# A change to a kernel

A Trainium2 kernel in raw Bass. Each change is traced through the code before it is run; then its result is given, and at the end why.

## The inputs

From the reference program:

~~~python
kernel_name = 'mk_hybrid_d1_jaxref_r8_55ced4'
~~~

The reference program's inputs, by name, type and shape:

~~~text
L0_attn_a_x: float32 [8, 256, 256]
L0_attn_a_nu_log: float32 [32]
L0_attn_a_theta_log: float32 [32]
L0_attn_a_B_re: float32 [32, 256]
L0_attn_a_B_im: float32 [32, 256]
L0_attn_a_C_re: float32 [256, 32]
L0_attn_a_C_im: float32 [256, 32]
L0_attn_a_D: float32 [256]
L0_attn_b_Wq: float32 [256, 256]
L0_attn_b_bq: float32 [256]
L0_attn_b_Wk: float32 [256, 256]
L0_attn_b_bk: float32 [256]
L0_attn_b_Wv: float32 [256, 256]
L0_attn_b_bv: float32 [256]
L0_attn_b_Wo: float32 [256, 256]
L0_attn_b_bo: float32 [256]
L0_ffn_W_up: float32 [1024, 256]
L0_ffn_W_gate: float32 [1024, 256]
L0_ffn_W_down: float32 [256, 1024]
~~~

## The kernel

This version passes the check below. Parts that the changes do not touch are left out, as marked.

~~~python
import concourse.bass as bass
from concourse import mybir
from contextlib import ExitStack
def hybrid_block_kernel(nc, x, nu, theta, b_maps, c_maps, dvec,
                        wq, bq, wk, bk, wv, bv, wo, bo, w_up, w_gate, w_down, out):
    F32, F16, BF16, I32 = mybir.dt.float32, mybir.dt.float16, mybir.dt.bfloat16, mybir.dt.int32
    ALU, ACT, AX = mybir.AluOpType, mybir.ActivationFunctionType, mybir.AxisListType
    P = 128
    B, T, D = x.shape
    TT = T // P
    KD = D // P
    FE = w_up.shape[1]
    NE = FE // P
    H = 16
    HD = D // H
    HT = P // HD
    NST = c_maps.shape[0] // 4
    HG = 4
    NG = H // HG
    SLOT = HG * T + HG * P
    CR = 6 * HD
    LN_EPS, Q_EPS = 1e-5, 1e-8
    UP = 2.0 ** 11
    KHID = 0.25 / (UP * UP)
    NEG = -1.0e30
    ROUND = 12582912.0
    ROUND16 = 192.0
    TWO_PI = 6.283185
    BF16_ONES = 1.0 + 0x3F80 * 2.0 ** -23
    Q_PART = (0, 1, 2, 0, 0, 1)
    K_PART = (0, 1, 0, 1, 2, 0)
    NORM_SCALE = (1.0, UP, 1.0, UP)
    ctx = ExitStack()
    with ctx:
        def sb(name, shape, dt):
            return ctx.enter_context(nc.sbuf_tensor(name, shape, dt))
        def sem(name):
            return ctx.enter_context(nc.semaphore(name))
# ... lines 39 to 80 left out
        x2b = sb("x2b", [P, TT, D], F32)
        x3 = sb("x3", [P, TT, D], F32)
        x4 = sb("x4", [P, TT, D], F32)
        xd = sb("xd", [P, TT, D], F32)
# ... lines 85 to 92 left out
        rec = sb("rec", [P, 4, T], F32)
# ... lines 94 to 104 left out
        v_s = sb("v_s", [P, TT, H, 2 * HD], F32)
# ... lines 106 to 121 left out
        ffn_ps = [ctx.enter_context(nc.psum_tensor(f"ffn_ps{n}", [P, 2, T], F32)) for n in range(3)]
        att_ps = ctx.enter_context(nc.psum_tensor("att_ps", [P, 3, 512], F32))
        att_side = ctx.enter_context(nc.psum_tensor("att_side", [P, 512], F32))
        ffn_side = ctx.enter_context(nc.psum_tensor("ffn_side", [P, 512], F32))
# ... lines 126 to 174 left out
        s_v = sem("v_done")
# ... lines 176 to 188 left out
        s_msk = sem("masked")
# ... lines 190 to 193 left out
        s_on = sem("heads_normalised")
        s_oT = sem("attention_ready")
        s_xbo = sem("bias_added")
        s_wo = sem("wo_done")
# ... lines 198 to 204 left out
        def head(g, slot):
            return g // 2 * (H // 2) + 2 * slot + g % 2
        N2 = 2 * NG
        ST = 16 * (len(Q_PART) + len(K_PART))
# ... lines 209 to 221 left out
        def settled(eng):
            eng.nop(nofuse=True)
# ... lines 224 to 264 left out
            def store(q):
                sp.wait_ge(s_res[1], q + 1)
                sp.dma_start(o_v[q], x4[:, :, :]).then_inc(s_out, 16)
            def first_trip():
                load_x(2)
                sp.wait_ge(s_ones, 1)
                sp.wait_ge(s_quant[1], NE // 2)
                sp.dma_start(k_st[1][CR:CR + 3], k_even[CR:CR + 3]).then_inc(s_odd, 16)
                first_stacks()
# ... lines 274 to 277 left out
            def trip(b, odd, load=True):
                if load:
                    load_x(b + 3)
                max_rows(b, odd)
                sp.wait_ge(s_lt, b * N2)
                settled(sp)
                stacks(b + 1, 1 - odd)
                store(b - 1)
                sp.wait_ge(s_out, b * 16)
                settled(sp)
            def last_trip(b, odd):
                max_rows(b, odd)
                store(b - 1)
                sp.wait_ge(s_out, b * 16)
# ... lines 292 to 305 left out
        def _(pool):
            g = nc.gpsimd
            n = [0]
            def link(ins):
                n[0] += 1
                ins.then_inc(s_pprep, 1)
                pool.wait_ge(s_pprep, n[0])
            g.iota(steps_i[:, :], pattern=[[1, T]], base=0, channel_multiplier=0)
            g.memset(expo[:, 0:1], -0.5)
# ... lines 315 to 319 left out
            def norm_rstd(n_, q):
                pool.wait_ge(s_mv[n_], q + 1)
                settled(pool)
                g.tensor_scalar(vs[:, n_], mv[:, n_, :, 1], LN_EPS, NORM_SCALE[n_] ** -2,
                                ALU.add, ALU.mult).then_inc(s_vs[n_], 1)
                pool.wait_ge(s_vs[n_], q + 1)
                g.tensor_tensor(rstd[:, n_], vs[:, n_], expo[:, 0:1].to_broadcast([P, TT]),
                                ALU.pow).then_inc(s_rstd[n_], 1)
            def skip_scale(q):
                for t in range(TT):
                    pool.wait_ge(s_h[0], q * TT + t + 1)
                    g.tensor_tensor(xd[:, t], h[0][:, t], d_b[:, :], ALU.mult).then_inc(s_dh, 1)
            def skip_add(q):
                for t in range(TT):
                    pool.wait_ge(s_dh, q * TT + t + 1)
                    g.tensor_tensor(xd[:, t], xd[:, t], xin[:, t], ALU.add).then_inc(s_xd, 1)
            def skip(q, apart=False):
                skip_scale(q)
                if apart:
                    pool.wait_ge(s_rec, q * 2 + 2)
                skip_add(q)
            def hidden_low(f, q, u):
                pool.wait_ge(s_hhi[f], q * (NE // 2) + u + 1)
                g.tensor_tensor(hid_lo[:, 2 * u:2 * u + 2], hid[:, u % 2], hid_hi[:, 2 * u:2 * u + 2],
                                ALU.subtract).then_inc(s_hlo[f], 1)
            def add_bias(q, first):
                pool.wait_ge(s_res[0], q + 1)
                if not first:
                    pool.wait_ge(s_x3, q)
                for t in range(TT):
                    ins = g.tensor_tensor(x2b[:, t], x2[:, t], bo_b[:, :], ALU.add)
                ins.then_inc(s_xbo, 1)
            def mask(q, k):
                v = pexp[:, k % 2]
                for m, blocks in enumerate((v[:, 0:HG * T].rearrange("p (h q) -> p h q", h=HG)[:, :, 0:P],
                                            v[:, HG * T:SLOT].rearrange("p (h q) -> p h q", h=HG))):
                    pool.wait_ge(s_exp, q * N2 + 2 * k + m + 1)
                    settled(pool)
                    g.affine_select(out=blocks, in_=blocks, compare_op=ALU.is_ge, fill=0.0, base=0,
                                    pattern=[[0, HG], [1, P]], channel_multiplier=-1).then_inc(s_msk, 1)
            g.memset(ones[:, :], 1.0)
            g.memset(ident_b[:, :], 0.0)
            link(g.memset(causal[:, :], 0.0))
            g.affine_select(out=ident_b[:, :], in_=ident_b[:, :], compare_op=ALU.not_equal, fill=1.0, base=0,
                            pattern=[[-1, P]], channel_multiplier=1)
            g.affine_select(out=causal[:, :], in_=causal[:, :], compare_op=ALU.is_ge, fill=NEG, base=0,
                            pattern=[[-1, P]], channel_multiplier=1).then_inc(s_const, 1)
            g.memset(v_s[:, :, :, :], 1.0).then_inc(s_const, 1)
            pool.wait_ge(s_omg, 1)
            g.tensor_tensor(col[:, 5:6], col[:, 4:5], expo[:, 1:2], ALU.pow).then_inc(s_gam, 1)
            norm_rstd(0, 0)
            pool.wait_ge(s_maps, 16 * len(maps))
            skip(0, apart=True)
            norm_rstd(1, 0)
            def first_trip():
                hidden_low(0, 0, 0)
                norm_rstd(0, 1)
                for u in range(1, NE // 2):
                    hidden_low(0, 0, u)
                skip_scale(1)
                pool.wait_ge(s_rec, 3)
                skip_add(1)
                norm_rstd(2, 0)
                norm_rstd(1, 1)
                pool.wait_ge(s_first, 8)
                add_bias(0, first=True)
                hidden_low(0, 1, 0)
                norm_rstd(0, 2)
                skip_scale(2)
            def second_trip():
                for u in range(1, NE // 2):
                    hidden_low(0, 1, u)
                pool.wait_ge(s_rec, 6)
                skip_add(2)
                norm_rstd(2, 1)
                norm_rstd(1, 2)
                mask(0, 0)
                mask(0, 1)
                norm_rstd(0, 3)
                mask(0, 2)
                mask(0, 3)
                skip(3)
                hidden_low(0, 2, 0)
            def trip(b, rec=True, load=True):
                norm_rstd(3, b - 1)
                hidden_low(0, b + 1, 1)
                add_bias(b, first=False)
                hidden_low(0, b + 1, 2)
                hidden_low(0, b + 1, 3)
                norm_rstd(2, b + 1)
                if rec:
                    norm_rstd(1, b + 2)
                hidden_low(1, b - 1, 0)
                mask(b, 0)
                hidden_low(1, b - 1, 1)
                mask(b, 1)
                mask(b, 2)
                mask(b, 3)
                if load:
                    norm_rstd(0, b + 3)
                hidden_low(1, b - 1, 2)
                hidden_low(1, b - 1, 3)
                if load:
                    skip(b + 3)
                if rec:
                    hidden_low(0, b + 2, 0)
            def last_trip(b):
                norm_rstd(3, b - 1)
                add_bias(b, first=False)
                hidden_low(1, b - 1, 0)
                mask(b, 0)
                mask(b, 1)
                hidden_low(1, b - 1, 1)
                mask(b, 2)
                mask(b, 3)
                hidden_low(1, b - 1, 2)
                hidden_low(1, b - 1, 3)
            first_trip()
            second_trip()
            with nc.gpsimd.Fori(1, B - 3) as b:
                trip(b)
            trip(B - 3, load=False)
            trip(B - 2, load=False, rec=False)
            last_trip(B - 1)
            norm_rstd(3, B - 1)
            for u in range(NE // 2 - 1):
                hidden_low(1, B - 1, u)
        @block.scalar
        def _(act):
            a = nc.scalar
            def copy_hT(n, q, src=None):
                act.wait_ge(s_tr[n], q + 1)
                dst = hT[n] if n in hT else hT_hi[n]
                src = side[n] if src is None else src
                a.copy(dst[:, :, :], src[:, :].rearrange("p (k t) -> p k t", k=KD)).then_inc(s_hi[n], 1)
            def tanh(f, q, u):
                act.wait_ge(s_ug[f], q * NE + 2 * u + 1)
                if u >= 2:
                    act.wait_ge(s_up1[f], q * (NE // 2) + u - 1)
                a.activation(th[:, u % 2], ffn_ps[2 * u % 3][:, :], ACT.Tanh,
                             scale=k_tanh[:, 0:1]).then_inc(s_th[f], 1)
            def high(f, q, u):
                act.wait_ge(s_hid[f], q * (NE // 2) + u + 1)
                a.copy(hid_hi[:, 2 * u:2 * u + 2], hid[:, u % 2]).then_inc(s_hhi[f], 1)
            def swiglu(f, q, us):
                for u in us:
                    tanh(f, q, u)
                    if u:
                        high(f, q, u - 1)
            def biased(q, m):
                act.wait_ge(s_qk, q * 2 + m + 1)
                for t in range(KD):
                    ins = a.activation(qk[:, m * KD + t], att_ps[:, m, t * T:(t + 1) * T], ACT.Identity,
                                       bias=(bq4, bk_c)[m][:, t:t + 1], scale=(HD ** -0.5, 1.0)[m])
                ins.then_inc(s_qkb, 1)
            def max_turned(q):
                act.wait_ge(s_mt, q + 1)
                a.copy(nmax_t[:, :], att_side[0:3 * H, 0:P].bitcast(BF16)).then_inc(s_ms, 1)
            def exp(q, k):
                if k >= 2:
                    act.wait_ge(s_pv, q * NG + k - 1)
                for m, (c0, c1, src) in enumerate((
                        (0, HG * T, att_ps[:, 0:2, :].rearrange("p a b -> p (a b)")),
                        (HG * T, SLOT, att_ps[:, 2, :]))):
                    act.wait_ge(s_lt, q * N2 + 2 * k + m + 1)
                    a.activation(pexp[:, k % 2, c0:c1], src, ACT.Exp).then_inc(s_exp, 1)
            def copy_heads(q):
                act.wait_ge(s_pv, q * NG + 2)
                a.copy(uT[:, :], att_side[:, :]).then_inc(s_uc, 1)
            act.wait_ge(s_nu, 32)
            a.activation(col[:, 0:1], nu_c[:, :], ACT.Exp)
            a.activation(col[:, 1:2], th_c[:, :], ACT.Exp).then_inc(s_theta, 1)
            act.wait_ge(s_mag, 1)
            a.activation(col[:, 3:4], col[:, 2:3], ACT.Exp).then_inc(s_theta, 1)
            act.wait_ge(s_theta, 2)
            a.activation(col[:, 14:15], col[:, 3:4], ACT.Sin)
            copy_hT(0, 0)
            act.wait_ge(s_phase, 1)
            a.activation(sin_t[:, :], turn[:, 0], ACT.Sin, scale=TWO_PI)
            act.wait_ge(s_phase, 2)
            a.activation(cos_t[:, :], turn[:, 1], ACT.Sin, scale=TWO_PI).then_inc(s_sin, 1)
            def magnitudes(m):
                act.wait_ge(s_wf[m], 16)
                a.activation(absw[m], w_f[m][:, :], ACT.Abs, accum_out=wsum[:, m:m + 1]).then_inc(s_abs, 1)
            def sign(m, u):
                c = FE // 2
                a.activation(signs[m][:, u * c:(u + 1) * c], w_f[m][:, u * c:(u + 1) * c],
                             ACT.Sign).then_inc(s_sgn[m], 1)
            magnitudes(0)
            a.activation(signs[0], w_f[0][:, :], ACT.Sign).then_inc(s_sgn[0], 1)
            magnitudes(1)
            a.activation(signs[1], w_f[1][:, :], ACT.Sign).then_inc(s_sgn[1], 1)
            magnitudes(2)
            copy_hT(1, 0)
            act.wait_ge(s_tab, 1)
            a.activation(col[:, 13:14], k_tanh[:, 0:1], ACT.Tanh)
            sign(2, 0)
            sign(2, 1)
            def first_trip():
                tanh(0, 0, 0)
                sign(2, 2)
                sign(2, 3)
                tanh(0, 0, 1)
                high(0, 0, 0)
                tanh(0, 0, 2)
                high(0, 0, 1)
                tanh(0, 0, 3)
                high(0, 0, 2)
                copy_hT(0, 1)
                high(0, 0, 3)
                act.wait_ge(s_w, 16 * len(att_weights))
                a.activation(bq4[:, :], bq_c[:, :], ACT.Copy, scale=HD ** -0.5).then_inc(s_bq, 1)
                act.wait_ge(s_bq, 1)
                copy_hT(2, 0)
                biased(0, 0)
                biased(0, 1)
                copy_hT(1, 1)
                tanh(0, 1, 0)
                tanh(0, 1, 1)
                high(0, 1, 0)
# ... lines 540 to 559 left out
            def trip(b, rec=True):
                if rec:
                    copy_hT(0, b + 2)
                tanh(0, b + 1, 2)
                high(0, b + 1, 1)
                tanh(0, b + 1, 3)
                copy_hT(3, b - 1)
                high(0, b + 1, 2)
                high(0, b + 1, 3)
                act.wait_ge(s_dn[0], b + 2)
                tanh(1, b - 1, 0)
                copy_hT(2, b + 1)
                tanh(1, b - 1, 1)
                max_turned(b)
                biased(b + 1, 0)
                high(1, b - 1, 0)
                biased(b + 1, 1)
                if rec:
                    copy_hT(1, b + 2)
                exp(b, 0)
                tanh(1, b - 1, 2)
                high(1, b - 1, 1)
                exp(b, 1)
                tanh(1, b - 1, 3)
                exp(b, 2)
                high(1, b - 1, 2)
                copy_heads(b)
                exp(b, 3)
                high(1, b - 1, 3)
                if rec:
                    tanh(0, b + 2, 0)
                    tanh(0, b + 2, 1)
                    act.wait_ge(s_dn[1], b)
                    high(0, b + 2, 0)
            def last_trip(b):
                copy_hT(3, b - 1)
                max_turned(b)
                tanh(1, b - 1, 0)
                tanh(1, b - 1, 1)
                exp(b, 0)
                exp(b, 1)
                tanh(1, b - 1, 2)
                exp(b, 2)
                exp(b, 3)
                tanh(1, b - 1, 3)
# ... lines 605 to 614 left out
        def _(dve):
# ... lines 616 to 621 left out
            def moments(m, q, src):
                for t in range(TT):
                    ins = v.bn_stats(stats[:, m, t], src[:, t])
                ins.then_inc(s_st0[m], 1)
                dve.wait_ge(s_st0[m], q + 1)
                settled(dve)
                for t in range(TT):
                    ins = v.bn_aggr(mv[:, m, t], stats[:, m, t])
                ins.then_inc(s_mv[m], 1)
            def normalise(m, q, src):
                dve.wait_ge(s_rstd[m], q + 1)
                for t in range(TT):
                    v.tensor_scalar(h[m][:, t], src[:, t], mv[:, m, t, 0:1], rstd[:, m, t:t + 1],
                                          ALU.subtract, ALU.mult).then_inc(s_h[m], 1)
            def low(m, q, src=None):
                dve.wait_ge(s_hi[m], q + 1)
                src = side[m] if src is None else src
                v.tensor_tensor(hT_lo[m][:, :, :], src[:, :].rearrange("p (k t) -> p k t", k=KD),
                                hT_hi[m][:, :, :], ALU.subtract).then_inc(s_lo[m], 1)
            def states(q):
                dve.wait_ge(s_bu, q + 1)
                lo, hi = slice(0, 2 * NST), slice(2 * NST, P)
                v.scalar_tensor_tensor(rec[lo, 0], att_side[lo, 0:T], col[lo, 5:6], cos_t[lo, :], ALU.mult, ALU.mult)
                v.scalar_tensor_tensor(rec[lo, 1], att_side[hi, 0:T], col[lo, 12:13], sin_t[lo, :], ALU.mult,
                                       ALU.mult).then_inc(s_rot, 1)
                dve.wait_ge(s_rot, q * 2 + 1)
                v.tensor_tensor(rec[lo, 2], rec[lo, 0], rec[lo, 1], ALU.add).then_inc(s_rot, 1)
                dve.wait_ge(s_rot, q * 2 + 2)
                v.tensor_tensor_scan(rec[lo, 3], decay[lo, :], rec[lo, 2], 0.0, ALU.mult, ALU.add).then_inc(s_rec, 1)
# ... lines 651 to 655 left out
            def recurrence(q):
                states(q)
                rotate_back(q)
# ... lines 659 to 664 left out
            def hidden(f, q, ks):
                for k in ks:
                    u = k // 2
                    if k % 2 == 0:
                        dve.wait_ge(s_th[f], q * (NE // 2) + u + 1)
                        if u >= 2:
                            dve.wait_ge(s_hlo[f], q * (NE // 2) + u - 1)
                        v.scalar_tensor_tensor(up1[:, u % 2], th[:, u % 2], 1.0, ffn_ps[k % 3][:, :],
                                               ALU.add, ALU.mult).then_inc(s_up1[f], 1)
                    else:
                        dve.wait_ge(s_ug[f], q * NE + k + 1)
                        dve.wait_ge(s_up1[f], q * (NE // 2) + u + 1)
                        v.scalar_tensor_tensor(hid[:, u % 2], up1[:, u % 2], KHID, ffn_ps[k % 3][:, :],
                                               ALU.mult, ALU.mult).then_inc(s_hid[f], 1)
            def ffn_residual(f, q, src, dst):
                dve.wait_ge(s_dn[f], q + 1)
                v.scalar_tensor_tensor(dst[:, :, :].rearrange("p t d -> p (t d)"), ffn_side[:, :], k_down[:, 1:2],
                                       src[:, :, :].rearrange("p t d -> p (t d)"),
                                       ALU.mult, ALU.add).then_inc(s_res[f], 1)
            def take_v(q):
                dve.wait_ge(s_v, q + 1)
                for t in range(TT):
                    ins = v.tensor_tensor(v_s[:, t, :, 0:HD],
                                          att_ps[:, 2, t * D:(t + 1) * D].rearrange("p (h d) -> p h d", h=H),
                                          bv_b[:, :].rearrange("p (h d) -> p h d", h=H), ALU.add)
                ins.then_inc(s_vr, 1)
# ... lines 691 to 700 left out
            def part0(q):
                dve.wait_ge(s_qkb, q * 2 + 2)
                v.tensor_copy(parts[:, 0], qk[:, :, :]).then_inc(s_p0, 1)
            def part1(q):
                dve.wait_ge(s_r1, q)
                v.tensor_copy(parts[:, 1], qk_r[:, :, :]).then_inc(s_p1, 1)
            def rest1(q):
                dve.wait_ge(s_p0, q)
                v.tensor_tensor(qk_r[:, :, :], qk[:, :, :], parts[:, 0], ALU.subtract).then_inc(s_r1, 1)
            def part2(q):
                dve.wait_ge(s_p1, q)
                v.tensor_tensor(parts[:, 2], qk_r[:, :, :], parts[:, 1], ALU.subtract).then_inc(s_p2, 1)
            def row_max(q, g):
                hs = slice(head(g, 0), head(g, HG - 1) + 1, 2)
                dve.wait_ge(s_s, q * N2 + 2 * g + 1)
                v.tensor_reduce(nmax[:, 1, hs], att_ps[:, 0:2, :].rearrange("p a (h k) -> p (a h) k", k=T), AX.X,
                                ALU.max, negate=True).then_inc(s_max, 1)
                dve.wait_ge(s_s, q * N2 + 2 * g + 2)
                v.tensor_reduce(nmax[:, 0, hs], att_ps[:, 2, :].rearrange("p (h k) -> p h k", k=P), AX.X,
                                ALU.max, negate=True).then_inc(s_max, 1)
# ... lines 721 to 729 left out
            def normalise_heads(q, half):
                if half == 0:
                    dve.wait_ge(s_uc, q + 1)
                    src = uT
                else:
                    dve.wait_ge(s_pv, q * NG + NG)
                    src = att_side
                v.transpose(heads_t[:, half], src[:, :]).then_inc(s_ut, 1)
                dve.wait_ge(s_ut, q * 2 + half + 1)
                u = heads_t[:, half].rearrange("p (g b e) -> p g b e", g=2, e=2 * HD)
                v.reciprocal(rsum[:, half], u[:, :, :, HD]).then_inc(s_rs, 1)
                dve.wait_ge(s_rs, q * 2 + half + 1)
                v.tensor_tensor(o[:, half].rearrange("p (b g d) -> p g b d", g=2, d=HD), u[:, :, :, 0:HD],
                                rsum[:, half].unsqueeze(3).to_broadcast([P, 2, T // 32, HD]), ALU.mult).then_inc(s_on, 1)
                dve.wait_ge(s_on, q * 2 + half + 1)
                v.transpose(oT[:, half], o[:, half]).then_inc(s_oT, 1)
            def turn_last(q, i, half, gs, src):
                dve.wait_ge(s_pv, q * NG + 2 + i)
                cols = slice(gs.start * T, gs.stop * T)
                v.transpose(heads_t[:, half, cols], src).then_inc(s_ut, 1)
                dve.wait_ge(s_ut, q * 2 + i + 1)
                u = heads_t[:, half].rearrange("p (g b e) -> p g b e", g=2, e=2 * HD)[:, gs]
                v.reciprocal(rsum[:, half, gs], u[:, :, :, HD]).then_inc(s_rs, 1)
                dve.wait_ge(s_rs, q * 2 + i + 1)
                v.tensor_tensor(o[:, half].rearrange("p (b g d) -> p g b d", g=2, d=HD)[:, gs], u[:, :, :, 0:HD],
                                rsum[:, half, gs].unsqueeze(3).to_broadcast([P, gs.stop - gs.start, T // 32, HD]),
                                ALU.mult).then_inc(s_on, 1)
            def turn_back_last(q, i, half):
                dve.wait_ge(s_on, q * 2 + i + 1)
                v.transpose(oT[:, half], o[:, half]).then_inc(s_oT, 1)
            def high_here(q, u):
                dve.wait_ge(s_hid[1], q * (NE // 2) + u + 1)
                v.tensor_copy(hid_hi[:, 2 * u:2 * u + 2], hid[:, u % 2]).then_inc(s_hhi[1], 1)
            def residual3(q, dst):
                dve.wait_ge(s_wo, q + 1)
                dve.wait_ge(s_xbo, q + 1)
                v.tensor_tensor(dst[:, :, :].rearrange("p t d -> p (t d)"), att_side[:, :],
                                x2b[:, :, :].rearrange("p t d -> p (t d)"), ALU.add).then_inc(s_x3, 1)
                dve.wait_ge(s_x3, q + 1)
# ... lines 769 to 786 left out
            link(v.tensor_scalar(turn[:, 0], steps[:, :], col[:, 9:10], None, ALU.mult))
            normalise(0, 0, xin)
            link(v.tensor_scalar(turn[:, 1], turn[:, 0], ROUND, ROUND, ALU.add, ALU.subtract))
            link(v.tensor_tensor(turn[:, 2], turn[:, 0], turn[:, 1], ALU.subtract))
# ... lines 791 to 808 left out
            def quantise(m, us):
                for u in us:
                    dve.wait_ge(s_sgn[m], u + 1 if m == 2 else 1)
                    if m == 2:
                        out, at = wd_q[:, 2 * u:2 * u + 2], slice(2 * u, 2 * u + 2)
                        mag, sgn_w = (t.rearrange("p (k e) -> p k e", e=D)[:, at] for t in (absw[m], signs[m]))
                    else:
                        at = slice(2 * P * u, 2 * P * (u + 1))
                        out = (wu_q, wg_q)[m][:, :, at]
                        mag, sgn_w = (t.rearrange("p (k e) -> p k e", e=FE)[:, :, at] for t in (absw[m], signs[m]))
                    v.scalar_tensor_tensor(out, mag, whalf[:, m:m + 1], sgn_w, ALU.is_gt,
                                           ALU.mult).then_inc(s_quant[m], 1)
            recurrence(0)
            threshold(0)
            v.tensor_scalar(k_tanh[:, :], wscale[:, 0:1], 0.5 / UP, None, ALU.mult).then_inc(s_tab, 1)
            quantise(0, (0,))
            residual1(0)
            moments(1, 0, x1)
            quantise(0, (1, 2))
            normalise(1, 0, x1)
            quantise(0, (3,))
            threshold(1)
            quantise(1, (0,))
            low(1, 0)
            quantise(1, (1, 2, 3))
            dve.wait_ge(s_tot, 3)
            link(v.tensor_scalar(wscale[:, 2:3], att_ps[:, 2, 0:1], 1.0 / (D * FE), Q_EPS, ALU.mult, ALU.add))
            link(v.tensor_scalar(whalf[:, 2:3], wscale[:, 2:3], 0.5, None, ALU.mult))
            def first_trip():
                hidden(0, 0, (0, 1))
                dve.wait_ge(s_x, 32)
                moments(0, 1, xin)
                hidden(0, 0, (2, 3, 4, 5))
                normalise(0, 1, xin)
                hidden(0, 0, (6, 7))
                quantise(2, range(NE // 2))
                states(1)
                link(v.tensor_scalar(k_down[:, 0:1], wscale[:, 0:1], wscale[:, 1:2], 2.0, ALU.mult, ALU.mult))
                link(v.tensor_scalar(k_down[:, 1:2], k_down[:, 0:1], wscale[:, 2:3], None, ALU.mult))
                ffn_residual(0, 0, x1, x2)
                dve.wait_ge(s_res[0], 1)
                moments(2, 0, x2)
                rotate_back(1)
                normalise(2, 0, x2)
                residual1(1)
                moments(1, 1, x1)
                normalise(1, 1, x1)
                first_parts(0)
                low(1, 1)
                first_parts(1)
                hidden(0, 1, (0, 1))
                take_v(0)
                dve.wait_ge(s_x, 48)
                moments(0, 2, xin)
                hidden(0, 1, (2, 3))
                normalise(0, 2, xin)
            def second_trip():
                hidden(0, 1, (4, 5, 6, 7))
                recurrence(2)
                row_max(0, 0)
                dve.wait_ge(s_xbo, 1)
                ffn_residual(0, 1, x1, x2)
                dve.wait_ge(s_res[0], 2)
                moments(2, 1, x2)
                row_max(0, 1)
                normalise(2, 1, x2)
                row_max(0, 2)
                residual1(2)
                row_max(0, 3)
                max_parts(0)
                moments(1, 2, x1)
                dve.wait_ge(s_x, 64)
                moments(0, 3, xin)
                normalise(1, 2, x1)
                low(1, 2)
                part0(1)
                rest1(1)
                hidden(0, 2, (0,))
                part1(1)
                part2(1)
                hidden(0, 2, (1,))
                normalise(0, 3, xin)
                normalise_heads(0, 0)
                hidden(0, 2, (2,))
                normalise_heads(0, 1)
                take_v(1)
                hidden(0, 2, (3,))
                residual3(0, x3)
            def trip(b, rec=True, load=True):
                moments(3, b - 1, x3)
                row_max(b, 0)
                normalise(3, b - 1, x3)
                hidden(0, b + 1, (4,))
                row_max(b, 1)
                hidden(0, b + 1, (5,))
                low(3, b - 1)
                hidden(0, b + 1, (6, 7))
                row_max(b, 2)
                if rec:
                    states(b + 2)
                dve.wait_ge(s_xbo, b + 1)
                ffn_residual(0, b + 1, x1, x2)
                dve.wait_ge(s_res[0], b + 2)
                moments(2, b + 1, x2)
                if rec:
                    rotate_back(b + 2)
                normalise(2, b + 1, x2)
                row_max(b, 3)
                max_parts(b)
                if rec:
                    residual1(b + 2)
                    moments(1, b + 2, x1)
                hidden(1, b - 1, (0, 1))
                if rec:
                    normalise(1, b + 2, x1)
                hidden(1, b - 1, (2, 3))
                part0(b + 1)
                if rec:
                    low(1, b + 2)
                hidden(1, b - 1, (4,))
                rest1(b + 1)
                hidden(1, b - 1, (5,))
                part1(b + 1)
                hidden(1, b - 1, (6, 7))
                part2(b + 1)
                if load:
                    dve.wait_ge(s_x, b * 16 + 64)
                    moments(0, b + 3, xin)
                normalise_heads(b, 0)
                normalise_heads(b, 1)
                if rec:
                    dve.wait_ge(s_hlo[1], b * (NE // 2) - 1)
                    hidden(0, b + 2, (0,))
                take_v(b + 1)
                if load:
                    normalise(0, b + 3, xin)
                if rec:
                    hidden(0, b + 2, (1,))
                    dve.wait_ge(s_hlo[1], b * (NE // 2))
                    hidden(0, b + 2, (2,))
                ffn_residual(1, b - 1, x3, x4)
                dve.wait_ge(s_res[1], b)
                if not rec:
                    row_max(b + 1, 0)
                residual3(b, x3)
                if rec:
                    hidden(0, b + 2, (3,))
            def last_trip(b):
                row_max(b, 1)
                moments(3, b - 1, x3)
                row_max(b, 2)
                normalise(3, b - 1, x3)
                row_max(b, 3)
                max_parts(b)
                low(3, b - 1)
                hidden(1, b - 1, (0, 1))
                high_here(b - 1, 0)
                hidden(1, b - 1, (2, 3))
                high_here(b - 1, 1)
                hidden(1, b - 1, (4, 5))
                high_here(b - 1, 2)
                turn_last(b, 0, 0, slice(0, 2), att_side[:, :])
                turn_back_last(b, 0, 0)
                turn_last(b, 1, 1, slice(0, 1), ffn_side[:, 0:T])
                hidden(1, b - 1, (6,))
                turn_last(b, 2, 1, slice(1, 2), att_side[:, 0:T])
                turn_back_last(b, 2, 1)
                hidden(1, b - 1, (7,))
                high_here(b - 1, 3)
                dve.wait_ge(s_xbo, b + 1)
                for t in range(TT):
                    dve.wait_ge(s_wo_half, t + 1)
                    v.tensor_tensor(x1[:, t], last_wo[t], x2b[:, t], ALU.add).then_inc(s_last, 1)
                    dve.wait_ge(s_last, 2 * t + 1)
                    v.bn_stats(stats[:, 3, t], x1[:, t]).then_inc(s_last, 1)
                dve.wait_ge(s_last, 2 * TT)
                settled(dve)
                for t in range(TT):
                    ins = v.bn_aggr(mv[:, 3, t], stats[:, 3, t])
                ins.then_inc(s_mv[3], 1)
                normalise(3, b, x1)
            first_trip()
            second_trip()
            with nc.vector.Fori(1, B - 3) as b:
                trip(b)
            trip(B - 3, load=False)
            trip(B - 2, load=False, rec=False)
            last_trip(B - 1)
            low(3, B - 1, att_side)
            ffn_residual(1, B - 2, x3, x4)
            hidden(1, B - 1, range(NE))
            dve.wait_ge(s_hhi[1], B * (NE // 2))
            v.tensor_tensor(hid_lo[:, NE - 2:NE], hid[:, 1], hid_hi[:, NE - 2:NE], ALU.subtract).then_inc(s_last_lo, 1)
            dve.wait_ge(s_out, (B - 1) * 16)
            for t, src in enumerate(last_down):
                dve.wait_ge(s_dn_half, t + 1)
                v.scalar_tensor_tensor(x4[:, t], src, k_down[:, 1:2], x1[:, t], ALU.mult,
                                       ALU.add).then_inc(s_res_half, 1)
        @block.tensor
        def _(pe):
            t_ = nc.tensor
            def transpose_norm(m, q, out=None):
                out = side[m] if out is None else out
                for t in range(TT):
                    pe.wait_ge(s_h[m], q * TT + t + 1)
                    for c in range(KD):
                        ins = t_.transpose(out[:, c * T + t * P:c * T + (t + 1) * P],
                                           h[m][:, t, c * P:(c + 1) * P], ident[:, :])
                ins.then_inc(s_tr[m], 1)
            def input_maps(q):
                pe.wait_ge(s_hi[0], q + 1)
                for c in range(KD):
                    both = bu_w[:, c].rearrange("p m n -> p (m n)")[:, 2 * NST:6 * NST]
                    ins = t_.matmul(att_side[:, 0:T], both, hT[0][:, c], start=(c == 0), stop=(c == KD - 1))
                ins.then_inc(s_bu, 1)
            def output_map(q):
                pe.wait_ge(s_rec, q * 2 + 2)
                for t in range(TT):
                    ins = t_.matmul(att_side[:, t * D:(t + 1) * D], rec_o[:, t * P:(t + 1) * P], c_w[:, :],
                                    start=True, stop=True)
                ins.then_inc(s_y, 1)
            def up_gate(f, q, ks, fresh=False):
                m = 2 * f + 1
                if ks[0] == 0:
                    pe.wait_ge(s_hi[m], q + 1)
                    pe.wait_ge(s_lo[m], q + 1)
                for k in ks:
                    u, j = k // 2, k % 2
                    if fresh:
                        pe.wait_ge(s_quant[j], u + 1)
                    if k >= 3 and j:
                        pe.wait_ge(s_up1[f], q * (NE // 2) + u)
                    elif k >= 3:
                        pe.wait_ge(s_hid[f], q * (NE // 2) + u - 1)
                    for e in (2 * u, 2 * u + 1):
                        for c in range(KD):
                            for part, src in enumerate((hT_hi[m], hT_lo[m])):
                                ins = t_.matmul(ffn_ps[k % 3][:, e % 2], (wu_q, wg_q)[j][:, c, e * P:(e + 1) * P],
                                                src[:, c], start=(c == 0 and part == 0),
                                                stop=(c == KD - 1 and part == 1))
                    ins.then_inc(s_ug[f], 1)
            def down(f, q, t, fresh=False):
                for e in range(NE):
                    if fresh:
                        pe.wait_ge(s_quant[2], e // 2 + 1)
                    if t == 0 and e in (0, NE - 2):
                        pe.wait_ge(s_hlo[f], q * (NE // 2) + NE // 2 - (e == 0))
                    for part, src in enumerate((hid_hi, hid_lo)):
                        ins = t_.matmul(ffn_side[:, t * D:(t + 1) * D], src[:, e, t * P:(t + 1) * P], wd_q[:, e],
                                        start=(e == 0 and part == 0), stop=(e == NE - 1 and part == 1))
                if t == TT - 1:
                    ins.then_inc(s_dn[f], 1)
            def project(q, m):
# ... lines 1062 to 1067 left out
            def project_v(q):
                for t in range(TT):
                    for c in range(KD):
                        ins = t_.matmul(att_ps[:, 2, t * D:(t + 1) * D], hT[2][:, c, t * P:(t + 1) * P],
                                        wv_s[:, c], start=(c == 0), stop=(c == KD - 1))
                ins.then_inc(s_v, 1)
            def scores(q, g, odd):
                if g == 0:
                    pe.wait_ge(s_st, q * ST + ST)
                    pe.wait_ge(s_vr, q + 1)
                else:
                    pe.wait_ge(s_max, q * N2 + 2 * g - 1)
                m2 = causal[:, :].unsqueeze(1).to_broadcast([P, 2, P])
                for j in range(HG // 2):
                    t_.matmul(att_ps[:, j, :].rearrange("p (h k) -> p h k", h=2)[:, :, P:T], ident_b[:, :], m2,
                              start=True, stop=False, skip_group_check=True)
                    for hh in range(2):
                        hd = head(g, 2 * j + hh)
                        ins = t_.matmul(att_ps[:, j, hh * T:(hh + 1) * T], q_st[odd][0:CR, hd, P:T], k_st[odd][0:CR, hd],
                                        start=False, stop=(hh == 1), skip_group_check=True)
                ins.then_inc(s_s, 1)
                if g:
                    pe.wait_ge(s_max, q * N2 + 2 * g)
                m4 = causal[:, :].unsqueeze(1).to_broadcast([P, HG, P])
                t_.matmul(att_ps[:, 2, :].rearrange("p (h k) -> p h k", h=HG), ident_b[:, :], m4,
                          start=True, stop=False, skip_group_check=True)
                for hh in range(HG):
                    hd = head(g, hh)
                    ins = t_.matmul(att_ps[:, 2, hh * P:(hh + 1) * P], q_st[odd][0:CR, hd, 0:P],
                                    k_st[odd][0:CR, hd, 0:P],
                                    start=False, stop=(hh == HG - 1), skip_group_check=True)
                ins.then_inc(s_s, 1)
# ... lines 1100 to 1106 left out
            def logits_t(q, g, odd):
                if g == 0:
                    pe.wait_ge(s_mr, q * 48 + 48)
                    pe.wait_ge(s_max, q * N2 + N2)
                else:
                    pe.wait_ge(s_exp, q * N2 + 2 * g - 1)
                for hh in range(HG):
# ... lines 1114 to 1123 left out
                ins.then_inc(s_lt, 1)
            def weigh_v(q, g, last=False):
                pe.wait_ge(s_msk, q * N2 + 2 * g + 1)
                bank, c0 = att_side, (g % 2) * T
                if last and g >= 2:
                    bank, c0 = (ffn_side, att_side)[g - 2], 0
                    if g == 3:
                        pe.wait_ge(s_ut, q * 2 + 1)
                elif g == 2:
                    pe.wait_ge(s_uc, q + 1)
                for hh in range(HG):
                    t_.matmul(bank[32 * hh:32 * hh + 32, c0:c0 + T], v_s[:, 0, head(g, hh)],
                              pexp[:, g % 2, hh * T:(hh + 1) * T], start=True, stop=False, skip_group_check=True)
                pe.wait_ge(s_msk, q * N2 + 2 * g + 2)
                for hh in range(HG):
                    ins = t_.matmul(bank[32 * hh:32 * hh + 32, c0 + P:c0 + T], v_s[:, 1, head(g, hh)],
                                    pexp[:, g % 2, HG * T + hh * P:HG * T + (hh + 1) * P],
                                    start=False, stop=True, skip_group_check=True)
                ins.then_inc(s_pv, 1)
            def project_out(q):
                pe.wait_ge(s_oT, q * 2 + 2)
                for t in range(TT):
                    for c in range(KD):
                        ins = t_.matmul(att_side[:, t * D:(t + 1) * D], oT[:, c, t * P:(t + 1) * P], wo_s[:, c],
                                        start=(c == 0), stop=(c == KD - 1))
                ins.then_inc(s_wo, 1)
            def stay_busy(n, bank=None):
                for _ in range(n):
                    out = att_ps[:, 2, :] if bank is None else bank[:, :, :].rearrange("p a t -> p (a t)")
                    t_.matmul(out.rearrange("p (h k) -> p h k", h=HG), ident_b[:, :],
                              ident_b[:, :].unsqueeze(1).to_broadcast([P, HG, P]), start=True, stop=True)
# ... lines 1155 to 1160 left out
            def total(m):
                pe.wait_ge(s_abs, m + 1)
                t_.matmul(att_ps[:, m, 0:1], ones[:, :], wsum[:, m:m + 1], start=True, stop=True).then_inc(s_tot, 1)
# ... lines 1164 to 1172 left out
            def first_trip():
                up_gate(0, 0, range(NE), fresh=True)
                transpose_norm(0, 1)
                stay_busy(3)
                input_maps(1)
                down(0, 0, 0, fresh=True)
                down(0, 0, 1)
                stay_busy(11)
                output_map(1)
                transpose_norm(2, 0)
                stay_busy(3)
                pe.wait_ge(s_w, 16 * len(att_weights))
                pe.wait_ge(s_const, 3)
                project(0, 0)
                project(0, 1)
                transpose_norm(1, 1)
                project_v(0)
                up_gate(0, 1, (0, 1, 2, 3))
            def second_trip():
                up_gate(0, 1, (4, 5))
                transpose_norm(0, 2)
                up_gate(0, 1, (6,))
                input_maps(2)
                up_gate(0, 1, (7,))
                down(0, 1, 0)
                scores(0, 0, 0)
                down(0, 1, 1)
                scores(0, 1, 0)
                output_map(2)
                scores(0, 2, 0)
                transpose_norm(2, 1)
                scores(0, 3, 0)
                pe.wait_ge(s_max, N2 - 1)
                project(1, 0)
                pe.wait_ge(s_x1, 3)
                turn_max(0)
                transpose_norm(1, 2)
                project(1, 1)
                up_gate(0, 2, (0,))
                pe.wait_ge(s_qkb, 4)
                logits_t(0, 0, 0)
                up_gate(0, 2, (1,))
                logits_t(0, 1, 0)
                weigh_v(0, 0)
                logits_t(0, 2, 0)
                up_gate(0, 2, (2,))
                weigh_v(0, 1)
                logits_t(0, 3, 0)
                weigh_v(0, 2)
                up_gate(0, 2, (3,))
                weigh_v(0, 3)
                pe.wait_ge(s_exp, N2)
                project_v(1)
                project_out(0)
            def trip(b, odd, rec=True):
                pe.wait_ge(s_x3, b)
                if rec:
                    transpose_norm(0, b + 2)
                scores(b, 0, odd)
                up_gate(0, b + 1, (4, 5))
                scores(b, 1, odd)
                up_gate(0, b + 1, (6,))
                transpose_norm(3, b - 1)
                up_gate(0, b + 1, (7,))
                if rec:
                    input_maps(b + 2)
                scores(b, 2, odd)
                pe.wait_ge(s_up1[0], b * (NE // 2) + 2 * (NE // 2))
                up_gate(1, b - 1, (0,))
                down(0, b + 1, 0)
                down(0, b + 1, 1)
                scores(b, 3, odd)
                up_gate(1, b - 1, (1, 2))
                if rec:
                    output_map(b + 2)
                transpose_norm(2, b + 1)
                pe.wait_ge(s_max, b * N2 + N2 - 1)
                project(b + 1, 0)
                if rec:
                    pe.wait_ge(s_x1, b + 3)
                turn_max(b)
                project(b + 1, 1)
                up_gate(1, b - 1, (3, 4))
                if rec:
                    pe.wait_ge(s_hi[2], b + 2)
                    transpose_norm(1, b + 2)
                pe.wait_ge(s_qkb, b * 2 + 4)
                logits_t(b, 0, odd)
                up_gate(1, b - 1, (5,))
                logits_t(b, 1, odd)
                up_gate(1, b - 1, (6,))
                weigh_v(b, 0)
                logits_t(b, 2, odd)
                up_gate(1, b - 1, (7,))
                weigh_v(b, 1)
                logits_t(b, 3, odd)
                if rec:
                    pe.wait_ge(s_up1[1], b * (NE // 2))
                    up_gate(0, b + 2, (0,))
                weigh_v(b, 2)
                pe.wait_ge(s_exp, b * N2 + N2)
                project_v(b + 1)
                weigh_v(b, 3)
                if rec:
                    pe.wait_ge(s_hid[1], b * (NE // 2))
                    up_gate(0, b + 2, (1,))
                down(1, b - 1, 0)
                if rec:
                    up_gate(0, b + 2, (2,))
                down(1, b - 1, 1)
                if not rec:
                    scores(b + 1, 0, 1 - odd)
                project_out(b)
                if rec:
                    up_gate(0, b + 2, (3,))
            def last_trip(b, odd):
                scores(b, 1, odd)
                scores(b, 2, odd)
                scores(b, 3, odd)
                transpose_norm(3, b - 1)
                pe.wait_ge(s_hid[1], (b - 1) * (NE // 2))
                stay_busy(8, ffn_ps[2])
                pe.wait_ge(s_x3, b)
                turn_max(b)
                up_gate(1, b - 1, (0, 1, 2, 3))
                logits_t(b, 0, odd)
                up_gate(1, b - 1, (4,))
                logits_t(b, 1, odd)
                weigh_v(b, 0, last=True)
                logits_t(b, 2, odd)
                up_gate(1, b - 1, (5,))
                weigh_v(b, 1, last=True)
                logits_t(b, 3, odd)
                weigh_v(b, 2, last=True)
                up_gate(1, b - 1, (6,))
                weigh_v(b, 3, last=True)
                up_gate(1, b - 1, (7,))
                pe.wait_ge(s_oT, b * 2 + 2)
                for t in range(TT):
                    for c in range(KD):
                        ins = t_.matmul(last_wo[t], oT[:, c, t * P:(t + 1) * P], wo_s[:, c],
                                        start=(c == 0), stop=(c == KD - 1))
                    ins.then_inc(s_wo_half, 1)
                down(1, b - 1, 0)
            first_trip()
            pe.wait_ge(s_ones, 1)
            second_trip()
            pe.wait_ge(s_odd, 16)
            with nc.tensor.Fori(1, B - 4, 2) as b:
                trip(b, 1)
                trip(b + 1, 0)
            trip(B - 3, 1)
            trip(B - 2, 0, rec=False)
            last_trip(B - 1, 1)
            transpose_norm(3, B - 1, att_side)
            down(1, B - 2, 1)
            up_gate(1, B - 1, range(NE))
            pe.wait_ge(s_res[1], B - 1)
            for e0, e1 in ((0, 4), (4, 6), (6, NE)):
                if e1 == NE:
                    pe.wait_ge(s_last_lo, 1)
                else:
                    pe.wait_ge(s_hlo[1], (B - 1) * (NE // 2) + e1 // 2)
                for t, dst in enumerate(last_down):
                    for e in range(e0, e1):
                        for part, src in enumerate((hid_hi, hid_lo)):
                            ins = t_.matmul(dst, src[:, e, t * P:(t + 1) * P], wd_q[:, e],
                                            start=(e == 0 and part == 0), stop=(e == NE - 1 and part == 1))
                    if e1 == NE:
                        ins.then_inc(s_dn_half, 1)
def kernel(**inputs):
    import numpy as np
    import concourse.bacc as bacc
    from concourse.bass_utils import run_bass_kernel_spmd
    a = {k.replace("L0_attn_a_", "a_").replace("L0_attn_b_", "b_").replace("L0_ffn_", "f_"): np.asarray(v)
         for k, v in inputs.items()}
    heads = lambda w: w.reshape(8, 2, 16, 256).transpose(3, 1, 2, 0).reshape(256, 256)
    bias = lambda b: b.reshape(8, 2, 16).transpose(2, 0, 1).reshape(128, 2)
    b_re, b_im, c_re, c_im = (a[k].T for k in ("a_B_re", "a_B_im", "a_C_re", "a_C_im"))
    laid = {
        "x": a["a_x"],
        "nu": np.tile(a["a_nu_log"], 4).reshape(128, 1), "theta": np.tile(a["a_theta_log"], 4).reshape(128, 1),
        "b_maps": np.stack([np.concatenate([b_re, b_im] * 2, 1), np.concatenate([b_im, b_re] * 2, 1)], 1),
        "c_maps": np.concatenate([c_re, c_im, c_im, c_re], 0),
        "d": a["a_D"],
        "wq": heads(a["b_Wq"]), "bq": bias(a["b_bq"]), "wk": heads(a["b_Wk"]), "bk": bias(a["b_bk"]),
        "wv": a["b_Wv"].T, "bv": a["b_bv"], "wo": a["b_Wo"].T, "bo": a["b_bo"],
        "w_up": a["f_W_up"].T, "w_gate": a["f_W_gate"].T, "w_down": a["f_W_down"].T,
    }
    nc = bacc.Bacc("TRN2", target_bir_lowering=False, num_devices=1)
    arrays, args = {}, []
    for name, v in laid.items():
        v = np.ascontiguousarray(v)
        arrays[f"in_{name}"] = v
        args.append(nc.dram_tensor(f"in_{name}", v.shape, mybir.dt.from_np(v.dtype), kind="ExternalInput").ap())
    args.append(nc.dram_tensor("out_0", a["a_x"].shape, mybir.dt.float32, kind="ExternalOutput").ap())
    hybrid_block_kernel(nc, *args)
    r = run_bass_kernel_spmd(nc, [arrays], core_ids=[0])
    return r.results[0]["out_0"]
~~~

## The check

Each version is built for the chip and then run in the instruction-level simulator with its race detector on. The run must end, and the outputs must be finite and agree with the reference within bounds. A version can fail by a data race, a semaphore race, a deadlock, NaN or inf, wrong values, a read of memory that it has not written, or a refusal by the build. The simulator fills memory that was never written with NaN and refuses most reads of bytes that still belong to an earlier tile.

## Change 1, to the kernel above

~~~diff
--- before.py
+++ after.py
@@ -432,6 +432,7 @@
                 hidden_low(1, b - 1, 1)
                 mask(b, 2)
                 mask(b, 3)
+                pool.wait_ge(s_oT, b * 2 + 2)
                 hidden_low(1, b - 1, 2)
                 hidden_low(1, b - 1, 3)
             first_trip()
@@ -897,12 +898,19 @@
             def trip(b, rec=True, load=True):
                 moments(3, b - 1, x3)
                 row_max(b, 0)
-                normalise(3, b - 1, x3)
-                hidden(0, b + 1, (4,))
-                row_max(b, 1)
-                hidden(0, b + 1, (5,))
-                low(3, b - 1)
-                hidden(0, b + 1, (6, 7))
+                if rec:
+                    normalise(3, b - 1, x3)
+                    hidden(0, b + 1, (4,))
+                    row_max(b, 1)
+                    hidden(0, b + 1, (5,))
+                    low(3, b - 1)
+                    hidden(0, b + 1, (6, 7))
+                else:
+                    hidden(0, b + 1, (4, 5))
+                    normalise(3, b - 1, x3)
+                    row_max(b, 1)
+                    hidden(0, b + 1, (6, 7))
+                    low(3, b - 1)
                 row_max(b, 2)
                 if rec:
                     states(b + 2)
@@ -925,36 +933,46 @@
                 part0(b + 1)
                 if rec:
                     low(1, b + 2)
-                hidden(1, b - 1, (4,))
-                rest1(b + 1)
-                hidden(1, b - 1, (5,))
-                part1(b + 1)
-                hidden(1, b - 1, (6, 7))
-                part2(b + 1)
+                    hidden(1, b - 1, (4,))
+                    rest1(b + 1)
+                    hidden(1, b - 1, (5,))
+                    part1(b + 1)
+                    hidden(1, b - 1, (6, 7))
+                    part2(b + 1)
+                else:
+                    rest1(b + 1)
+                    hidden(1, b - 1, (4,))
+                    part1(b + 1)
+                    hidden(1, b - 1, (5,))
+                    part2(b + 1)
+                    hidden(1, b - 1, (6, 7))
                 if load:
                     dve.wait_ge(s_x, b * 16 + 64)
                     moments(0, b + 3, xin)
                 normalise_heads(b, 0)
+                if not rec:
+                    take_v(b + 1)
                 normalise_heads(b, 1)
                 if rec:
                     dve.wait_ge(s_hlo[1], b * (NE // 2) - 1)
                     hidden(0, b + 2, (0,))
-                take_v(b + 1)
+                    take_v(b + 1)
                 if load:
                     normalise(0, b + 3, xin)
                 if rec:
                     hidden(0, b + 2, (1,))
                     dve.wait_ge(s_hlo[1], b * (NE // 2))
                     hidden(0, b + 2, (2,))
+                if not rec:
+                    row_max(b + 1, 0)
                 ffn_residual(1, b - 1, x3, x4)
                 dve.wait_ge(s_res[1], b)
                 if not rec:
-                    row_max(b + 1, 0)
+                    row_max(b + 1, 1)
                 residual3(b, x3)
                 if rec:
                     hidden(0, b + 2, (3,))
             def last_trip(b):
-                row_max(b, 1)
                 moments(3, b - 1, x3)
                 row_max(b, 2)
                 normalise(3, b - 1, x3)
@@ -970,10 +988,9 @@
                 turn_last(b, 0, 0, slice(0, 2), att_side[:, :])
                 turn_back_last(b, 0, 0)
                 turn_last(b, 1, 1, slice(0, 1), ffn_side[:, 0:T])
-                hidden(1, b - 1, (6,))
                 turn_last(b, 2, 1, slice(1, 2), att_side[:, 0:T])
                 turn_back_last(b, 2, 1)
-                hidden(1, b - 1, (7,))
+                hidden(1, b - 1, (6, 7))
                 high_here(b - 1, 3)
                 dve.wait_ge(s_xbo, b + 1)
                 for t in range(TT):
@@ -1279,14 +1296,15 @@
                 down(1, b - 1, 0)
                 if rec:
                     up_gate(0, b + 2, (2,))
+                else:
+                    scores(b + 1, 0, 1 - odd)
                 down(1, b - 1, 1)
                 if not rec:
-                    scores(b + 1, 0, 1 - odd)
+                    scores(b + 1, 1, 1 - odd)
                 project_out(b)
                 if rec:
                     up_gate(0, b + 2, (3,))
             def last_trip(b, odd):
-                scores(b, 1, odd)
                 scores(b, 2, odd)
                 scores(b, 3, odd)
                 transpose_norm(3, b - 1)
~~~

### Trace

1. Hunks in order.
 - Pool `last_trip`: adds `pool.wait_ge(s_oT, b * 2 + 2)` before `hidden_low(1, b - 1, 2)`.
 - DVE `trip`, `rec=False` only (b = B-2): `hidden(0, b + 1, (4, 5))` moves ahead of `normalise(3, …)`, and `low(3, …)` goes after hidden 6, 7. Touches `up1`, `hid`, `ffn_ps`, `h[3]`, `hT_lo[3]`.
 - Same trip: `rest1`, `part1`, `part2` each move one place earlier among hidden 4 to 7. Touches `qk_r`, `parts`.
 - Same trip: `take_v(b + 1)` moves between `normalise_heads(b, 0)` and `normalise_heads(b, 1)`. Touches `att_ps` bank 2 and `v_s`.
 - Same trip: `row_max(b + 1, 0)` goes before `ffn_residual`, and `row_max(b + 1, 1)` is placed after it. Touches `nmax`, `s_max`, `s_s`.
 - DVE `last_trip`: `row_max(b, 1)` removed; hidden 6 joins hidden 7 after the last turn.
 - PE `trip`, `rec=False`: `scores(b + 1, 0)` goes between the two `down` calls, `scores(b + 1, 1)` after them. `last_trip` loses `scores(b, 1)`.

2. Pool wait. With b = B-1 it asks for s_oT = 2B, which the two `turn_back_last` calls raise. Do those need anything the pool does after the wait? The DVE before them runs hidden 4, 5 of u = 2, which waits `s_hlo[1] >= q*4 + 1`, given by `hidden_low(…, 0)` ahead of the wait. `turn_last` needs `s_pv`, and so the masks, all four of which precede the wait. Afterwards hidden 6 needs `s_hlo[1] >= q*4 + 2`, already given by `hidden_low(…, 1)`. There is no cycle.

3. Hidden 4, 5 ahead of `normalise(3)`. PE issues scores(b,0), up_gate 4 and 5, scores(b,1), up_gate 6, then `transpose_norm(3)`. Gate 5 waits `s_up1 >= q*4 + 2`, from hidden 0 and 2 of the previous trip. So hidden 5's `s_ug` arrives without h[3]. The PE then waits for `s_h[3]`, which the DVE supplies next with no demand beyond `s_rstd[3]`. Hidden 6 and 7 need gates 6 and 7; gate 7 follows the transpose, and h[3] is already written by then. `low(3)` needs `s_hi[3]`, which act issues after tanh 3 and before later highs. tanh 3 needs `s_up1 >= q*4 + 2`. These waits can all be met.

4. The parts. `rest1` waits `s_p0`, `part1` waits `s_r1`, `part2` waits `s_p1`; the order among them is unchanged, and the hidden calls between touch `up1` and `hid` only. Nothing here depends on the moved neighbours. The stack code that reads `parts` is partly left out, but its printed call site is not moved.

5. `take_v(b + 1)`, before against after. It contains `dve.wait_ge(s_v, q + 1)` and writes `v_s[:, t, :, 0:HD]`. `v_s` is one buffer, `[P, TT, H, 2 * HD]`, with no batch parity. Its reader is `weigh_v`, through `v_s[:, 0, head(g, hh)]` and `v_s[:, 1, head(g, hh)]`.
 The PE order in this trip is `weigh_v(b, 2)`, `pe.wait_ge(s_exp, …)`, `project_v(b + 1)`, `weigh_v(b, 3)`. So `s_v = b + 2` is raised by `project_v(b + 1)`, ahead of the last reader of batch b's values.
 Could another wait place `weigh_v(b, 3)` before the write? Formerly `normalise_heads(b, 1)` stood first, with `dve.wait_ge(s_pv, q * NG + NG)`: s_pv = 4b + 4, raised by `weigh_v(b, 3)` itself. That wait is now behind `take_v`.

6. The other waits ahead of it on the DVE. `normalise_heads(b, 0)` waits `s_uc >= b + 1`; act raises it in `copy_heads(b)` after `s_pv >= 4b + 2`, that is, after `weigh_v(b, 1)`. Hidden 7 waits for `up_gate(1, b-1, (7,))`, which the PE issues before `weigh_v(b, 1)`. `load` is false, so no `s_x` wait stands there. The `s_ut`, `s_rs` and `s_on` waits are on the DVE's own work. None is raised after `weigh_v(b, 3)`.
 In the other direction, `weigh_v(b, 3)` waits `s_msk` at 8b + 7 and 8b + 8 only; it does not wait for `s_vr`, and needing it would be the wrong order anyway.
 With b = B-2, the DVE can write batch B-1's values at s_v = B while the PE reads batch B-2's for heads of group 3. Same SBUF bytes, a write and a read on two engines, ordered by nothing. The Trainium skill's architecture page says that the engines run in parallel and synchronise only through semaphores, and that unsynchronised access to the same memory is a real hazard.

7. Is the overlap real in bytes? `take_v` writes all 16 heads, columns 0 to 15, for t = 0 and 1. `weigh_v(b, 3)` takes four of those heads, all 32 columns, for both t. The bytes coincide. `weigh_v(b, 3)` must also await the pool's last masks, so the write may well come first in time; but the race exists even where timing is kind.

8. PSUM around the moved `take_v`: it reads `att_ps` bank 2, and `weigh_v(b, 3)` writes `att_side`, a separate tensor. `scores(b + 1, 0)` waits `s_vr >= b + 2` before overwriting bank 2. That side is ordered.

9. Scores and row maxima. `scores(b + 1, 1)` waits `s_max` at q*8 + 1 and q*8 + 2, both from `row_max(b + 1, 0)`, now ahead of `ffn_residual`. That row_max needs `s_s` from `scores(b + 1, 0)`, which precedes `down(…, 1)`. `ffn_residual` needs `down(…, 1)`, itself waiting for nothing from the DVE after row_max 0. Then `row_max(b + 1, 1)` meets `scores(b + 1, 1)`, and `residual3` meets `project_out`. In `last_trip`, `scores(b, 2)` waits q*8 + 3, already given. Counts match the removed calls.

10. Last trip's hidden 6 and 7: gate 6 precedes `weigh_v(b, 3)` on the PE and waits only `s_hid` for u = 2; gate 7 waits `s_up1` for u = 2. Neither needs hidden 6, so the turns can finish first. No hang appears.

11. Weighing. The printed semaphores leave no cycle, and no shape or operand form is new. The fault met is in step 6: `take_v(B-1)` overwrites `v_s` with nothing ordering it after `weigh_v(B-2, 3)`. The simulator's race detector should report it before any comparison of values; wrong values are only the secondary possibility. Forecast: data race on `v_s`.

Verdict before the run: it fails with a data race (chance of passing: 4 in 100).

### Result

The version failed with a data race.

~~~text
RaceCondition: Single-core race (core 0)
WRITE(v_s) without proper synchronization with prior op READ(v_s) which is PE instruction #2421, but this WRITE is only synchronized with PE instructions through #2420.
Prior Instruction I-4430 :  PE Matmult wait:S[masked]>=55 out=[dt.float32@att_side_set+256:[[512, 32], [1, 256]]] in=[dt.float32@pexp_set+1536:[[3072, 128], [1, 256]], dt.float32@v_s_set+288:[[1024, 128], [1, 32]]] start_tensor_calc=True stop_tensor_calc=False tile_size=(128, 32) tile_position=(0, 0) 
Current Instruction I-2025 : DVE TensorTensor wait:S[v_done]>=8 out=[dt.float32@v_s_set:[[1024, 128], [32, 16], [1, 16]]] in=[dt.float32@att_ps_set+1024:[[1536, 128], [1, 256]], dt.float32@bv_b_set:[[256, 128], [1, 256]]] op=AluOpType.add 
~~~

## Trying a fix

Steps 5 and 6 found this. The DVE's write of `v_s` waits only for `v_done` at 8, which `project_v(b + 1)` raises; the unsynchronised read is the matmul of `weigh_v(b, 3)` behind `masked` at 55, with b = 6. A repair must order `take_v` after that reader's `s_pv` increment.

~~~diff
--- before.py
+++ after.py
@@ -952,4 +952,5 @@
                 normalise_heads(b, 0)
                 if not rec:
+                    dve.wait_ge(s_pv, b * NG + NG)
                     take_v(b + 1)
                 normalise_heads(b, 1)
~~~

The count b * NG + NG is raised only by `weigh_v(b, 3)`, after its reads, so the write follows them. `normalise_heads(b, 1)` waits for the same count, and nothing ahead of that increment on PE, ACT or Pool needs `take_v(b + 1)`, so no cycle should appear. The remaining risk is a second race, likeliest where hidden 6 now follows the turns, since `last_wo` is placed in left-out lines. Chance of passing: 85 in 100.

The patched version passed the check.

The run confirms that the added wait closes the reported race and uncovers no other in the simulator; the version was not run on a chip. The patch cures the fault and keeps the early `take_v`, giving up only its overlap with `weigh_v(b, 3)`. With `rec=False`, issuing `weigh_v(b, 3)` before `project_v(b + 1)` is another place to mend. The forecast's worry over `last_wo` guessed at left-out lines.

## Why change 1 failed

The deciding rule, on the Trainium skill's architecture page, is that engines synchronise only through semaphores; the message names the write and the read that none orders. Before the change, the wait `s_pv >= q * NG + NG` in `normalise_heads(b, 1)` stood ahead of `take_v` and protected `v_s`. A chip is exposed too: if the write lands first, group 3 is weighted with the next batch's values.

The trace in hindsight. The forecast before the first run was right, and by the true cause: steps 5 and 6 found it.

Step 10 is false where it says that gate 6 "waits only `s_hid` for u = 2". For k = 6, u = 3, so the wait is `s_hid >= q*4 + 2`, which u = 0 and 1 meet: the last needed is u = 1. Its finding of no hang is unaffected.

Step 4's "touch `up1` and `hid` only" holds for writes alone: `hidden` also reads `th` and `ffn_ps`, which the parts do not use, so its conclusion stands. Step 4 leaves part of the stack code unseen, as it says. The patched version keeps the changes of steps 2, 3, 4, 9 and 10, and the moved `take_v` of step 5, so with the wait in place those raised no fault in the simulator.

To carry over. When a write to a single-buffered tensor is moved earlier on its engine, check which waits it moves ahead of, and whether some wait still ahead of it orders it after the last reader of the old contents.
